# Hand-synchronised five-engine kernel for group norm, 2×2 window attention and a pooled, resized attention branch

A Trainium2 kernel in raw Bass, reviewed for correctness before it was run.

## The reference

~~~python
import numpy as np
import jax
import jax.numpy as jnp
def _softmax(x, axis=-1):
    return jax.nn.softmax(x, axis=axis)
def _gelu(x):
    return jax.nn.gelu(x, approximate=True)
def _silu(x):
    return jax.nn.silu(x)
def _sigmoid(x):
    return jax.nn.sigmoid(x)
def _layernorm(x, axis=-1, eps=1e-05):
    m = jnp.mean(x, axis=axis, keepdims=True)
    v = jnp.var(x, axis=axis, keepdims=True)
    return (x - m) / jnp.sqrt(v + eps)
def _scatter_add(tgt, idx, src, axis=0):
    return tgt.at[idx].add(src)
def _segment_sum(src, seg, n):
    return jax.ops.segment_sum(src, seg, n)
kernel_name = 'mk_conv_preact_d1_conv_nchw512_r4_39bca0'
def setup_inputs(seed: int=0):
    np.random.seed(seed)
    _w = jnp.asarray
    def _rec_inputs():
        import jax
        import jax.numpy as jnp
        _gk = jax.random.key(seed)
        x = -0.000125 + 0.9999 * jax.random.normal(jax.random.fold_in(_gk, 1), (4, 128, 32, 32), jnp.float32)
        return x
    x = _rec_inputs()
    def _L0_conv_setup():
        import jax, jax.numpy as jnp
        import numpy as np
        WS = 2
        NH = 8
        def window_attn(x, Wqkv, bqkv, scale, ws=WS, nh=NH):
            B, H, W, C = x.shape
            hg, wg = (H // ws, W // ws)
            hd = C // nh
            xw = x.reshape(B, hg, ws, wg, ws, C).transpose(0, 1, 3, 2, 4, 5)
            qkv = (xw @ Wqkv + bqkv).reshape(B, hg * wg, ws * ws, 3, nh, hd)
            q, k, v = jnp.transpose(qkv, (3, 0, 1, 4, 2, 5))
            attn = jax.nn.softmax(jnp.einsum('bgnqd,bgnkd->bgnqk', q, k) * scale, axis=-1)
            o = jnp.einsum('bgnqk,bgnkd->bgnqd', attn, v)
            o = o.transpose(0, 1, 3, 2, 4).reshape(B, hg, wg, ws, ws, C)
            return o.transpose(0, 1, 3, 2, 4, 5).reshape(B, H, W, C)
        key = jax.random.key(seed)
        k1, k2, k3, k4, k5 = jax.random.split(key, 5)
        B, C, H, W = (4, 128, 32, 32)
        x = jax.random.normal(k1, (B, C, H, W), dtype=jnp.float32)
        Wqkv = jax.random.normal(k2, (C, 3 * C), dtype=jnp.float32) * 0.02
        bqkv = jax.random.normal(k3, (3 * C,), dtype=jnp.float32) * 0.02
        Wproj = jax.random.normal(k4, (C, C), dtype=jnp.float32) * 0.02
        bproj = jax.random.normal(k5, (C,), dtype=jnp.float32) * 0.02
        return {'x': x, 'Wqkv': Wqkv, 'bqkv': bqkv, 'Wproj': Wproj, 'bproj': bproj}
    _L0_conv_all = _L0_conv_setup()
    _L0_conv_in = {k: v for k, v in _L0_conv_all.items() if k in ('Wqkv', 'bqkv', 'Wproj', 'bproj')}
    del _L0_conv_all
    return {'x': x, 'L0_conv_Wqkv': _L0_conv_in['Wqkv'], 'L0_conv_bqkv': _L0_conv_in['bqkv'], 'L0_conv_Wproj': _L0_conv_in['Wproj'], 'L0_conv_bproj': _L0_conv_in['bproj']}
def reference(x, L0_conv_Wqkv, L0_conv_bqkv, L0_conv_Wproj, L0_conv_bproj):
    import jax
    import jax.numpy as jnp
    def _L0_conv_ref(x, Wqkv, bqkv, Wproj, bproj):
        import jax, jax.numpy as jnp
        import numpy as np
        WS = 2
        NH = 8
        def window_attn(x, Wqkv, bqkv, scale, ws=WS, nh=NH):
            B, H, W, C = x.shape
            hg, wg = (H // ws, W // ws)
            hd = C // nh
            xw = x.reshape(B, hg, ws, wg, ws, C).transpose(0, 1, 3, 2, 4, 5)
            qkv = (xw @ Wqkv + bqkv).reshape(B, hg * wg, ws * ws, 3, nh, hd)
            q, k, v = jnp.transpose(qkv, (3, 0, 1, 4, 2, 5))
            attn = jax.nn.softmax(jnp.einsum('bgnqd,bgnkd->bgnqk', q, k) * scale, axis=-1)
            o = jnp.einsum('bgnqk,bgnkd->bgnqd', attn, v)
            o = o.transpose(0, 1, 3, 2, 4).reshape(B, hg, wg, ws, ws, C)
            return o.transpose(0, 1, 3, 2, 4, 5).reshape(B, H, W, C)
        B, C, H, W = x.shape
        scale = (C // NH) ** (-0.5)
        xr = x.reshape(B, H, W, C)
        g = window_attn(xr, Wqkv, bqkv, scale) @ Wproj + bproj
        l = xr.reshape(B, C, H, W)
        l = l.reshape(B, C, H // 2, 2, W // 2, 2).mean(axis=(3, 5))
        h, w = (H // 2, W // 2)
        l = l.reshape(B, h, w, C)
        l = window_attn(l, Wqkv, bqkv, scale)
        l = l.reshape(B, C, h, w)
        px = jnp.pad(l, ((0, 0), (0, 0), (1, 0), (0, 0)), mode='reflect')
        lx = 0.5 * (px[:, :, :-1, :] + px[:, :, 1:, :])
        py = jnp.pad(l, ((0, 0), (0, 0), (0, 0), (0, 1)), mode='reflect')
        ly = 0.5 * (py[..., :-1] + py[..., 1:])
        l = jax.image.resize(lx + ly, (B, C, H, W), method='bilinear')
        l = l.reshape(B, H, W, C)
        return (g + l).transpose(0, 3, 1, 2)
    def _gn(v, G=32, eps=1e-05):
        B_, C_, H_, W_ = v.shape
        g = v.reshape(B_, G, C_ // G, H_, W_)
        m = jnp.mean(g, axis=(2, 3, 4), keepdims=True)
        s = jnp.var(g, axis=(2, 3, 4), keepdims=True)
        return ((g - m) / jnp.sqrt(s + eps)).reshape(v.shape)
    def _ln_c(v, eps=1e-06):
        m = jnp.mean(v, axis=1, keepdims=True)
        s = jnp.var(v, axis=1, keepdims=True)
        return (v - m) / jnp.sqrt(s + eps)
    def _ln_t(v, eps=1e-05):
        m = jnp.mean(v, axis=-1, keepdims=True)
        s = jnp.var(v, axis=-1, keepdims=True)
        return (v - m) / jnp.sqrt(s + eps)
    def _to_tokens(v):
        B_, C_, H_, W_ = v.shape
        return v.reshape(B_, C_, H_ * W_).transpose(0, 2, 1)
    def _from_tokens(t, like):
        B_, C_, H_, W_ = like.shape
        return t.transpose(0, 2, 1).reshape(B_, C_, H_, W_)
    x = x + _L0_conv_ref(_gn(x), L0_conv_Wqkv, L0_conv_bqkv, L0_conv_Wproj, L0_conv_bproj)
    return x
_drawn_inputs = setup_inputs
def setup_inputs(seed=0):
    import zlib
    import numpy as np
    out = dict(_drawn_inputs(seed))
    spreads = {}
    factors = {'L0_conv_bproj': 2.777}
    for name, (base, spread) in spreads.items():
        noise = np.random.default_rng([zlib.crc32(name.encode()), seed]).standard_normal(out[name].shape)
        drawn = base * np.exp(spread * noise) if base else spread * noise
        out[name] = jnp.asarray(drawn.astype(out[name].dtype))
    for name, factor in factors.items():
        out[name] = (out[name] * factor).astype(out[name].dtype)
    return out
~~~

## The kernel

A first version; none has passed the check yet.

The kernel normalises x per group, runs 2×2 window attention on ten tiles of 128 windows (eight full-resolution, two pooled) and adds the projection, the blurred and resized pooled branch and the residual. Score and value sums over head dimension and keys run on the tensor engine as accumulating fp32 transposes. Products are split between the vector engine (three queries) and GPSIMD (one). Small tensor jobs share one PSUM bank, `job_ps`, in the fixed order `JOBS`, and the statistics of batches 1 to 3 are scheduled inside the pipeline so that tile 0 can start early.

~~~python
from contextlib import ExitStack
import numpy as np
import concourse.bass as bass
from concourse import mybir
ALU = mybir.AluOpType
ACT = mybir.ActivationFunctionType
AX = mybir.AxisListType
F32 = mybir.dt.float32
BF16 = mybir.dt.bfloat16
B, C, H, W = 4, 128, 32, 32
PIX = H * W
P = 128
K = PIX // P
HEADS = 8
HD = C // HEADS
GROUP = 4
EPS = 1e-5
WIN = 4
TILE_W = 128
PAIRS = WIN * WIN
NS = PAIRS * HEADS
SCALE = HD ** -0.5
DVE_QUERIES = 3
POOL_QUERIES = WIN - DVE_QUERIES
HALVES = 2
CH = C // HALVES
TOK = CH * K
PH, PW = H // 2, W // 2
KL = PH * PW // P
TILES = [(0, 0), (0, 1), (None, 0), (1, 0), (1, 1), (None, 1), (2, 0), (2, 1), (3, 0), (3, 1)]
N = len(TILES)
POOLED = [n for n, t in enumerate(TILES) if t[0] is None]
FULL = [n for n, t in enumerate(TILES) if t[0] is not None]
STATS = [(0, 1), (1, 3)]
STEPS = range(-1, N + 1)
EARLY = {0: [("xt", 1, 0), ("xt", 1, 1), ("lt", 0)], 2: [("xt", 2, 0)], 3: [("xt", 2, 1)], 4: [("xt", 3, 0)],
         5: [("xt", 3, 1)]}
LATE = {-1: [("mean", 1), ("var", 1)], 2: [("lt", 1)], 3: [("out", 0)], 4: [("out", 1)], 5: [("out", 3)],
        6: [("out", 4)], 7: [("out", 6)], 8: [("out", 7)], 9: [("out", 8)], 10: [("out", 9)]}
PROLOGUE = [("mean", 0), ("var", 0), ("xt", 0, 0), ("xt", 0, 1)]
JOBS = PROLOGUE + [j for s in STEPS for j in EARLY.get(s, []) + LATE.get(s, [])]
def jobs_of(kinds):
    return [j for j in JOBS if j[0] in kinds]
def resize_blocks():
    def blur(n, front):
        m = np.zeros((n, n))
        for i in range(n):
            other = (i - 1 if i else 1) if front else (i + 1 if i < n - 1 else n - 2)
            m[i, i] += 0.5
            m[i, other] += 0.5
        return m
    def double(n):
        m = np.zeros((2 * n, n))
        for i in range(n):
            m[2 * i, i] += 0.75
            m[2 * i, max(i - 1, 0)] += 0.25
            m[2 * i + 1, i] += 0.75
            m[2 * i + 1, min(i + 1, n - 1)] += 0.25
        return m
    up_y, up_x = double(PH), double(PW)
    r = np.kron(up_y @ blur(PH, True), up_x) + np.kron(up_y, up_x @ blur(PW, False))
    r = r.T.reshape(KL, P, K, P)
    used = [(k, l) for k in range(K) for l in range(KL) if r[l, :, k].any()]
    return used, np.stack([r[l, :, k] for k, l in used], 1).astype(np.float32)
BLOCKS, RESIZE = resize_blocks()
def conv_attention_kernel(nc, x, w_qkv, b_qkv, w_proj, b_proj, resize, out):
    x_dram = x.rearrange("b c h w -> b c (h w)")
    out_dram = out.rearrange("b f h w -> b f (h w)")
    with ExitStack() as ctx:
        def sb(name, shape, dt=F32):
            return ctx.enter_context(nc.sbuf_tensor(name, shape, dt))
        def psum(name):
            return ctx.enter_context(nc.psum_tensor(name, [P, 512], F32))
        def sem(name):
            return ctx.enter_context(nc.semaphore(name))
        ident = sb("ident", [P, P])
        group_mean = sb("group_mean", [P, P])
        ones3 = sb("ones3", [3, P], BF16)
        half_pow = sb("half_pow", [P, B])
        w_sb = sb("w_sb", [P, 3 * C])
        wqk = sb("wqk", [P, 2, C])
        wp_sb = sb("wp_sb", [P, C])
        resize_sb = sb("resize_sb", [P, len(BLOCKS), P])
        bias3 = sb("bias3", [3, 2 * C])
        part = sb("part", [3, 3, 2 * C], BF16)
        rest = sb("rest", [3, 2, 2 * C])
        picked = sb("picked", [3, 2, 2 * C], BF16)
        bias_qk = sb("bias_qk", [3, 2 * C], BF16)
        bias_v = sb("bias_v", [P, 1])
        bias_p = sb("bias_p", [P, 1])
        x_sb = sb("x_sb", [P, B, PIX])
        xn = sb("xn", [P, B, PIX])
        rows2 = sb("rows2", [P, B, H * PW])
        pooled = sb("pooled", [P, B, PH * PW])
        bn = sb("bn", [P, B, 2, 6])
        mv = sb("mv", [P, B, 2])
        gstat = sb("gstat", [P, B, 2])
        dev = sb("dev", [P, B])
        dev2 = sb("dev2", [P, B])
        gvar = sb("gvar", [P, B])
        rstd = sb("rstd", [P, B])
        xt = sb("xt", [P, B, K * C])
        lt = sb("lt", [P, 2, 2 * KL * C])
        ot = sb("ot", [P, N, 512])
        out_sb = sb("out_sb", [P, N, TOK])
        q_sb = sb("q_sb", [P, 2, POOL_QUERIES * C])
        k_sb = sb("k_sb", [P, 2, WIN * C])
        v_sb = sb("v_sb", [P, 2, WIN * C])
        qk = sb("qk", [P, 2, PAIRS * C])
        pv = sb("pv", [P, 2, PAIRS * C])
        st_sb = sb("st_sb", [P, 2, TILE_W])
        row_max = sb("row_max", [P, 2, WIN * HEADS])
        shifted = sb("shifted", [P, 2, NS])
        expd = sb("expd", [P, 2, NS])
        denom = sb("denom", [P, 2, WIN * HEADS])
        inv = sb("inv", [P, 2, WIN * HEADS])
        prob = sb("prob", [P, 2, POOL_QUERIES * WIN * HEADS])
        q_ps = [psum("q_ps0"), psum("q_ps1")]
        k_ps = psum("k_ps")
        v_ps = psum("v_ps")
        sm_ps = [psum("sm_ps0"), psum("sm_ps1")]
        ot_ps = psum("ot_ps")
        job_ps = psum("job_ps")
        ST, SC, PR = slice(0, TILE_W), slice(TILE_W, TILE_W + NS), slice(2 * NS, 2 * NS + DVE_QUERIES * WIN * HEADS)
        x_loaded = [sem(f"x_loaded{b}") for b in range(B)]
        w_loaded, bias_loaded, bv_loaded, bp_loaded, wp_loaded, resize_loaded = (
            sem("w_loaded"), sem("bias_loaded"), sem("bv_loaded"), sem("bp_loaded"), sem("wp_loaded"),
            sem("resize_loaded"))
        out_stored = sem("out_stored")
        consts_set, consts_made = sem("consts_set"), sem("consts_made")
        bias_step, bias_made = sem("bias_step"), sem("bias_made")
        wqk_made = sem("wqk_made")
        bn_done, mv_done, gmean_read, dev_done, dev2_done, gvar_done = (
            sem("bn_done"), sem("mv_done"), sem("gmean_read"), sem("dev_done"), sem("dev2_done"), sem("gvar_done"))
        rstd_done, xn_done, rows_done, pooled_done = sem("rstd_done"), sem("xn_done"), sem("rows_done"), sem("pooled_done")
        qk_made, kq_out, v_made, v_out = sem("qk_made"), sem("kq_out"), sem("v_made"), sem("v_out")
        qk_dve, qk_pool, st_made, st_out, s_made = (
            sem("qk_dve"), sem("qk_pool"), sem("st_made"), sem("st_out"), sem("s_made"))
        max_done, shift_done, exp_done, denom_done, inv_done, prob_done = (
            sem("max_done"), sem("shift_done"), sem("exp_done"), sem("denom_done"), sem("inv_done"), sem("prob_done"))
        pv_dve, pv_pool, ot_made, ot_out = sem("pv_dve"), sem("pv_pool"), sem("ot_made"), sem("ot_out")
        job_made, job_act, job_dve = sem("job_made"), sem("job_act"), sem("job_dve")
        ACT_JOBS = jobs_of(("xt", "lt"))
        DVE_JOBS = jobs_of(("mean", "var", "out"))
        def after_reader(eng, job):
            if job in ACT_JOBS:
                eng.wait_ge(job_act, ACT_JOBS.index(job) + 1)
            else:
                eng.wait_ge(job_dve, DVE_JOBS.index(job) + 1)
        xt_view = xt[:, :, :].rearrange("f b (r s T w) -> f b r s T w", r=2, s=2, T=2)
        xt_rows = xt[:, :, :].rearrange("f b (n g m) -> f b g n m", g=2, m=8)
        job_full = job_ps[:, :].rearrange("f (r s n k2 c4) -> f k2 s n r c4", r=2, s=2, n=16, k2=2)
        ot_full = ot_ps[:, :].rearrange("f (k2 s i r c4) -> f s r i k2 c4", k2=4, s=2, i=8, r=2)
        ident_full = ident[:, :].rearrange("p (a b c) -> p a b c", a=8, b=4)
        ident_chan = ident[:, :].rearrange("p (a b c) -> p a b c", a=16, b=2)
        lt_view = lt[:, :, :].rearrange("f g (r s w) -> f g r s w", r=2, s=2)
        job_pool = job_ps[:, :].rearrange("f (r s b i j) -> f b s i r j", r=2, s=2, b=2, i=8)
        ot_pool = ot_ps[:, :].rearrange("f (b s i r j) -> f s r b i j", b=2, s=2, i=8, r=2)
        ident_pool = ident[:, :].rearrange("p (a b c) -> p a b c", a=2, b=8)
        ident_pchan = ident[:, :].rearrange("p (a b c) -> p a b c", a=8, b=2)
        def tokens(n, r, s):
            b, half = TILES[n]
            return lt_view[:, half, r, s] if b is None else xt_view[:, b, r, s, half]
        def query_key_operands(n, query, queries, i):
            to = qk[:, n % 2, :].rearrange("w (d q k h) -> w q k d h", d=HD, q=WIN, k=WIN)[:, query]
            q = queries[:, i * C:(i + 1) * C].rearrange("w (d h) -> w d h", d=HD).unsqueeze(1)
            keys = k_sb[:, n % 2, :].rearrange("w (k d h) -> w k d h", k=WIN, d=HD)
            return to, q.broadcast_to([P, WIN, HD, HEADS]), keys
        block = ctx.enter_context(nc.Block())
        @block.sync
        def _(sp):
            for b in range(B):
                sp.dma_start(x_sb[:, b, :], x_dram[b]).then_inc(x_loaded[b], 16)
            for i, (_, n) in enumerate(jobs_of(("out",))):
                b, half = TILES[n]
                sp.wait_ge(job_dve, DVE_JOBS.index(("out", n)) + 1)
                sp.dma_start(out_dram[b, :, half * TOK:(half + 1) * TOK], out_sb[:, n, :]).then_inc(out_stored, 16)
            sp.wait_ge(out_stored, 16 * len(FULL))
        @block.gpsimd
        def _(pool):
            nc.gpsimd.memset(ident[:, :], 0.0).then_inc(consts_set, 1)
            nc.gpsimd.memset(group_mean[:, :], 1.0 / GROUP).then_inc(consts_set, 1)
            nc.gpsimd.memset(half_pow[:, :], -0.5).then_inc(consts_set, 1)
            nc.gpsimd.memset(ones3[:, :], 1.0).then_inc(consts_set, 1)
            pool.wait_ge(consts_set, 4)
            nc.gpsimd.affine_select(out=ident[:, :], in_=ident[:, :], compare_op=ALU.not_equal, fill=1.0, base=0,
                                    pattern=[[-1, P]], channel_multiplier=1).then_inc(consts_made, 1)
            gm = group_mean[:, :].rearrange("p (g c) -> p g c", c=GROUP)
            nc.gpsimd.affine_select(out=gm, in_=gm, compare_op=ALU.is_ge, fill=0.0, base=0,
                                    pattern=[[-GROUP, P // GROUP], [0, GROUP]],
                                    channel_multiplier=1).then_inc(consts_set, 1)
            pool.wait_ge(consts_set, 5)
            nc.gpsimd.affine_select(out=gm, in_=gm, compare_op=ALU.is_ge, fill=0.0, base=GROUP - 1,
                                    pattern=[[GROUP, P // GROUP], [0, GROUP]],
                                    channel_multiplier=-1).then_inc(consts_made, 1)
            pool.wait_ge(bias_loaded, 16 * 3)
            pool.wait_ge(consts_made, 2)
            src = bias3[:, :].rearrange("p (a h d) -> p a d h", a=2, h=HEADS)
            steps = 0
            def step(ins):
                nonlocal steps
                steps += 1
                ins.then_inc(bias_step, 1)
                pool.wait_ge(bias_step, steps)
            first = part[:, 0, :].rearrange("p (a d h) -> p a d h", a=2, d=HD)
            r0 = rest[:, 0, :].rearrange("p (a d h) -> p a d h", a=2, d=HD)
            for a in range(2):
                step(nc.gpsimd.tensor_copy(first[:, a], src[:, a]))
                step(nc.gpsimd.tensor_tensor(r0[:, a], src[:, a], first[:, a], ALU.subtract))
            step(nc.gpsimd.tensor_copy(part[:, 1, :], rest[:, 0, :]))
            step(nc.gpsimd.tensor_tensor(rest[:, 1, :], rest[:, 0, :], part[:, 1, :], ALU.subtract))
            step(nc.gpsimd.tensor_copy(part[:, 2, :], rest[:, 1, :]))
            step(nc.gpsimd.tensor_scalar(picked[:, 0, :], part[:, 0, :], ident[0:3, 0:1], None, ALU.mult))
            step(nc.gpsimd.tensor_scalar(picked[:, 1, :], part[:, 1, :], ident[0:3, 1:2], None, ALU.mult))
            step(nc.gpsimd.tensor_tensor(picked[:, 0, :], picked[:, 0, :], picked[:, 1, :], ALU.add))
            step(nc.gpsimd.tensor_scalar(picked[:, 1, :], part[:, 2, :], ident[0:3, 2:3], None, ALU.mult))
            nc.gpsimd.tensor_tensor(bias_qk[:, :], picked[:, 0, :], picked[:, 1, :], ALU.add).then_inc(bias_made, 1)
            def inverse_std(g):
                b0, nb = STATS[g]
                pool.wait_ge(gvar_done, g + 1)
                nc.gpsimd.tensor_tensor(rstd[:, b0:b0 + nb], gvar[:, b0:b0 + nb], half_pow[:, b0:b0 + nb],
                                        ALU.pow).then_inc(rstd_done, 1)
            def average_pool(b):
                pool.wait_ge(xn_done, b + 1)
                pix = xn[:, b, :].rearrange("c (y x s) -> c s y x", s=2, x=PW)
                nc.gpsimd.tensor_tensor(rows2[:, b, :].rearrange("c (y x) -> c y x", x=PW), pix[:, 0], pix[:, 1],
                                        ALU.add).then_inc(rows_done, 1)
                pool.wait_ge(rows_done, b + 1)
                row = rows2[:, b, :].rearrange("c (y s x) -> c s y x", s=2, x=PW)
                nc.gpsimd.tensor_tensor(pooled[:, b, :].rearrange("c (y x) -> c y x", x=PW), row[:, 0], row[:, 1],
                                        ALU.add).then_inc(pooled_done, 1)
            def query_key(n):
                pool.wait_ge(kq_out, 2 * (n + 1))
                if n >= 2:
                    pool.wait_ge(st_made, n - 1)
                for i in range(POOL_QUERIES):
                    ins = nc.gpsimd.tensor_tensor(*query_key_operands(n, DVE_QUERIES + i, q_sb[:, n % 2, :], i),
                                                  ALU.mult)
                ins.then_inc(qk_pool, 1)
            def prob_value(n):
                pool.wait_ge(prob_done, 2 * (n + 1))
                pool.wait_ge(v_out, n + 1)
                if n >= 2:
                    pool.wait_ge(ot_made, n - 1)
                o = pv[:, n % 2, :].rearrange("w (q kh d) -> w q kh d", q=WIN, d=HD)[:, DVE_QUERIES:]
                p = prob[:, n % 2, :].rearrange("w (q kh) -> w q kh", q=POOL_QUERIES)
                v = v_sb[:, n % 2, :].rearrange("w (kh d) -> w kh d", d=HD)
                for i in range(POOL_QUERIES):
                    ins = nc.gpsimd.tensor_tensor(o[:, i], p[:, i].unsqueeze(2).broadcast_to([P, WIN * HEADS, HD]), v,
                                                  ALU.mult)
                ins.then_inc(pv_pool, 1)
            inverse_std(0)
            inverse_std(1)
            query_key(0)
            average_pool(0)
            average_pool(1)
            for n in range(N):
                if n + 1 < N:
                    query_key(n + 1)
                if n < 2:
                    average_pool(n + 2)
                prob_value(n)
        @block.scalar
        def _(act):
            act.dma_start(w_sb[:, :], w_qkv).then_inc(w_loaded, 16)
            for i in range(3):
                act.dma_start(bias3[i:i + 1, :], b_qkv[0:2 * C].rearrange("(a n) -> a n", a=1)).then_inc(bias_loaded, 16)
            act.dma_start(bias_v[:, :], b_qkv[2 * C:3 * C].rearrange("(p a) -> p a", a=1)).then_inc(bv_loaded, 16)
            act.dma_start(bias_p[:, :], b_proj.rearrange("(p a) -> p a", a=1)).then_inc(bp_loaded, 16)
            act.dma_start(wp_sb[:, :], w_proj).then_inc(wp_loaded, 16)
            act.dma_start(resize_sb[:, :, :], resize).then_inc(resize_loaded, 16)
            act.wait_ge(w_loaded, 16)
            for a in range(2):
                nc.scalar.copy(wqk[:, a, :].rearrange("c (d h) -> c d h", d=HD),
                               w_sb[:, a * C:(a + 1) * C].rearrange("c (h d) -> c d h", h=HEADS)).then_inc(wqk_made, 1)
            def read_job(job):
                act.wait_ge(job_made, JOBS.index(job) + 1)
                if job[0] == "xt":
                    _, b, half = job
                    nc.scalar.copy(xt_rows[:, b, half], job_ps[:, :].rearrange("f (n m) -> f n m", m=8)
                                   ).then_inc(job_act, 1)
                else:
                    nc.scalar.mul(lt[:, job[1], :], job_ps[:, :], 0.25).then_inc(job_act, 1)
            def queries_keys_out(n):
                act.wait_ge(qk_made, n + 1)
                if n >= 2:
                    act.wait_ge(qk_dve, n - 1)
                    act.wait_ge(qk_pool, n - 1)
                nc.scalar.copy(q_sb[:, n % 2, :], q_ps[n % 2][:, DVE_QUERIES * C:]).then_inc(kq_out, 1)
                nc.scalar.copy(k_sb[:, n % 2, :], k_ps[:, :]).then_inc(kq_out, 1)
            def values_out(n):
                act.wait_ge(v_made, n + 1)
                if n >= 2:
                    act.wait_ge(pv_dve, n - 1)
                    act.wait_ge(pv_pool, n - 1)
                nc.scalar.copy(v_sb[:, n % 2, :], v_ps[:, :]).then_inc(v_out, 1)
            def scores_t_out(n):
                act.wait_ge(st_made, n + 1)
                if n >= 2:
                    act.wait_ge(s_made, n - 1)
                nc.scalar.copy(st_sb[:, n % 2, :], sm_ps[n % 2][:, ST]).then_inc(st_out, 1)
            def exponent(n):
                act.wait_ge(shift_done, n + 1)
                if n >= 2:
                    act.wait_ge(prob_done, 2 * (n - 1))
                nc.scalar.activation(expd[:, n % 2, :], shifted[:, n % 2, :], ACT.Exp, scale=SCALE).then_inc(exp_done, 1)
            def attention_out(n):
                act.wait_ge(ot_made, n + 1)
                nc.scalar.activation(ot[:, n, :], ot_ps[:, :], ACT.Identity, bias=bias_v[:, 0:1]).then_inc(ot_out, 1)
            for job in PROLOGUE:
                if job in ACT_JOBS:
                    read_job(job)
            act.wait_ge(bv_loaded, 16)
            for s in [-2] + list(STEPS):
                if 0 <= s < N:
                    exponent(s)
                if 0 <= s - 1:
                    attention_out(s - 1)
                for job in EARLY.get(s, []):
                    read_job(job)
                if s + 2 < N:
                    queries_keys_out(s + 2)
                if 0 <= s + 1 < N:
                    scores_t_out(s + 1)
                if s + 2 < N:
                    values_out(s + 2)
                for job in LATE.get(s, []):
                    if job in ACT_JOBS:
                        read_job(job)
        @block.vector
        def _(dve):
            def batch_stats(g):
                b0, nb = STATS[g]
                for b in range(b0, b0 + nb):
                    dve.wait_ge(x_loaded[b], 16)
                    for i in range(2):
                        nc.vector.bn_stats(bn[:, b, i, :], x_sb[:, b, i * 512:(i + 1) * 512]).then_inc(bn_done, 1)
                for b in range(b0, b0 + nb):
                    dve.wait_ge(bn_done, 2 * (b + 1))
                    nc.vector.bn_aggr(mv[:, b, :], bn[:, b, :, :].rearrange("p i s -> p (i s)")).then_inc(mv_done, 1)
            def spread(g):
                b0, nb = STATS[g]
                bs = slice(b0, b0 + nb)
                dve.wait_ge(job_made, JOBS.index(("mean", g)) + 1)
                dve.wait_ge(mv_done, b0 + nb)
                nc.vector.tensor_copy(gstat[:, bs, :], job_ps[:, 0:2 * nb].rearrange("p (b s) -> p b s", s=2)
                                      ).then_inc(job_dve, 1)
                dve.wait_ge(job_dve, DVE_JOBS.index(("mean", g)) + 1)
                nc.vector.tensor_tensor(dev[:, bs], mv[:, bs, 0], gstat[:, bs, 0], ALU.subtract).then_inc(dev_done, 1)
                dve.wait_ge(dev_done, g + 1)
                nc.vector.tensor_tensor(dev2[:, bs], dev[:, bs], dev[:, bs], ALU.mult).then_inc(dev2_done, 1)
            def variance(g):
                b0, nb = STATS[g]
                bs = slice(b0, b0 + nb)
                dve.wait_ge(job_made, JOBS.index(("var", g)) + 1)
                nc.vector.scalar_tensor_tensor(out=gvar[:, bs], in0=job_ps[:, 0:nb], scalar=EPS, in1=gstat[:, bs, 1],
                                               op0=ALU.add, op1=ALU.add).then_inc(job_dve, 1)
                dve.wait_ge(job_dve, DVE_JOBS.index(("var", g)) + 1)
                nc.vector.tensor_copy(dev[:, bs], gvar[:, bs]).then_inc(gvar_done, 1)
            def normalise(g):
                b0, nb = STATS[g]
                dve.wait_ge(rstd_done, g + 1)
                for b in range(b0, b0 + nb):
                    nc.vector.tensor_scalar(xn[:, b, :], x_sb[:, b, :], gstat[:, b, 0:1], rstd[:, b:b + 1],
                                            ALU.subtract, ALU.mult).then_inc(xn_done, 1)
            def query_key(n):
                dve.wait_ge(kq_out, 2 * (n + 1))
                if n >= 2:
                    dve.wait_ge(st_made, n - 1)
                for i in range(DVE_QUERIES):
                    ins = nc.vector.tensor_tensor(*query_key_operands(n, i, q_ps[n % 2][:, :], i), ALU.mult)
                ins.then_inc(qk_dve, 1)
            def by_key(ap):
                return ap.rearrange("w (q k h) -> w q k h", q=WIN, k=WIN)
            def by_head(ap):
                return ap.rearrange("w (q h) -> w q h", q=WIN)
            def shift(n):
                dve.wait_ge(s_made, n + 1)
                sc = sm_ps[n % 2][:, SC]
                nc.vector.tensor_reduce(by_head(row_max[:, n % 2, :]),
                                        sc.rearrange("w (q k h) -> w q h k", q=WIN, k=WIN), AX.X,
                                        ALU.max).then_inc(max_done, 1)
                dve.wait_ge(max_done, n + 1)
                if n >= 2:
                    dve.wait_ge(exp_done, n - 1)
                nc.vector.tensor_tensor(by_key(shifted[:, n % 2, :]), by_key(sc),
                                        by_head(row_max[:, n % 2, :]).unsqueeze(2).broadcast_to([P, WIN, WIN, HEADS]),
                                        ALU.subtract).then_inc(shift_done, 1)
            def divide(n):
                dve.wait_ge(exp_done, n + 1)
                e = expd[:, n % 2, :]
                nc.vector.tensor_reduce(by_head(denom[:, n % 2, :]),
                                        e.rearrange("w (q k h) -> w q h k", q=WIN, k=WIN), AX.X,
                                        ALU.add).then_inc(denom_done, 1)
                dve.wait_ge(denom_done, n + 1)
                nc.vector.reciprocal(inv[:, n % 2, :], denom[:, n % 2, :]).then_inc(inv_done, 1)
                dve.wait_ge(inv_done, n + 1)
                if n >= 2:
                    dve.wait_ge(pv_pool, n - 1)
                by_q = by_head(inv[:, n % 2, :]).unsqueeze(2).broadcast_to([P, WIN, WIN, HEADS])
                nc.vector.tensor_tensor(prob[:, n % 2, :].rearrange("w (q k h) -> w q k h", q=POOL_QUERIES, k=WIN),
                                        by_key(e)[:, DVE_QUERIES:], by_q[:, DVE_QUERIES:],
                                        ALU.mult).then_inc(prob_done, 1)
                nc.vector.tensor_tensor(sm_ps[n % 2][:, PR].rearrange("w (q k h) -> w q k h", q=DVE_QUERIES, k=WIN),
                                        by_key(e)[:, 0:DVE_QUERIES], by_q[:, 0:DVE_QUERIES],
                                        ALU.mult).then_inc(prob_done, 1)
            def prob_value(n):
                dve.wait_ge(prob_done, 2 * (n + 1))
                dve.wait_ge(v_out, n + 1)
                if n >= 2:
                    dve.wait_ge(ot_made, n - 1)
                rows = WIN * HEADS
                o = pv[:, n % 2, :].rearrange("w (q kh d) -> w q kh d", q=WIN, d=HD)[:, 0:DVE_QUERIES]
                p = sm_ps[n % 2][:, PR].rearrange("w (q kh) -> w q kh", q=DVE_QUERIES)
                v = v_sb[:, n % 2, :].rearrange("w (kh d) -> w kh d", d=HD)
                nc.vector.tensor_tensor(o, p.unsqueeze(3).broadcast_to([P, DVE_QUERIES, rows, HD]),
                                        v.unsqueeze(1).broadcast_to([P, DVE_QUERIES, rows, HD]),
                                        ALU.mult).then_inc(pv_dve, 1)
            def result(n):
                b, half = TILES[n]
                dve.wait_ge(job_made, JOBS.index(("out", n)) + 1)
                order = "f (c k) -> f k c"
                nc.vector.scalar_tensor_tensor(
                    out=out_sb[:, n, :].rearrange(order, k=K), in0=job_ps[:, :].rearrange("f (k c) -> f k c", k=K),
                    scalar=bias_p[:, 0:1], in1=x_sb[:, b, half * TOK:(half + 1) * TOK].rearrange(order, k=K),
                    op0=ALU.add, op1=ALU.add).then_inc(job_dve, 1)
            batch_stats(0)
            spread(0)
            variance(0)
            normalise(0)
            batch_stats(1)
            spread(1)
            variance(1)
            query_key(0)
            normalise(1)
            dve.wait_ge(bp_loaded, 16)
            for s in range(N + 1):
                if s < N:
                    shift(s)
                if s + 1 < N:
                    query_key(s + 1)
                if s < N:
                    divide(s)
                    prob_value(s)
                for job in LATE.get(s, []):
                    if job[0] == "out":
                        result(job[1])
        @block.tensor
        def _(pe):
            def job_begins(job):
                j = JOBS.index(job)
                if j:
                    after_reader(pe, JOBS[j - 1])
            def do_job(job):
                job_begins(job)
                kind = job[0]
                if kind == "mean":
                    b0, nb = STATS[job[1]]
                    pe.wait_ge(mv_done, b0 + nb)
                    ins = nc.tensor.matmul(job_ps[:, 0:2 * nb], group_mean[:, :],
                                           mv[:, b0:b0 + nb, :].rearrange("p b s -> p (b s)"), start=True, stop=True)
                elif kind == "var":
                    b0, nb = STATS[job[1]]
                    pe.wait_ge(dev2_done, job[1] + 1)
                    ins = nc.tensor.matmul(job_ps[:, 0:nb], group_mean[:, :], dev2[:, b0:b0 + nb], start=True,
                                           stop=True)
                elif kind == "xt":
                    _, b, half = job
                    pe.wait_ge(xn_done, b + 1)
                    for i in range(4):
                        k = 4 * half + i
                        ins = nc.tensor.matmul(job_full[:, i // 2, i % 2], xn[:, b, k * P:(k + 1) * P], ident_chan,
                                               is_transpose=True, start=True, stop=True, skip_group_check=True)
                elif kind == "lt":
                    g = job[1]
                    pe.wait_ge(pooled_done, 2 * (g + 1))
                    for i in range(2):
                        for k in range(KL):
                            ins = nc.tensor.matmul(job_pool[:, i, k], pooled[:, 2 * g + i, k * P:(k + 1) * P],
                                                   ident_pchan, is_transpose=True, start=True, stop=True,
                                                   skip_group_check=True)
                else:
                    n = job[1]
                    b, half = TILES[n]
                    low = POOLED[b // 2]
                    pe.wait_ge(ot_out, max(n, low) + 1)
                    nc.tensor.matmul(job_ps[:, :], wp_sb[:, :], ot[:, n, :], start=True, stop=False)
                    lo = ot[:, low, :].rearrange("f (b l c) -> f b l c", b=2, l=KL)
                    for i, (k, l) in enumerate(BLOCKS):
                        ins = nc.tensor.matmul(job_ps[:, k * CH:(k + 1) * CH], resize_sb[:, i, :],
                                               lo[:, b % 2, l, half * CH:(half + 1) * CH], start=False,
                                               stop=(i == len(BLOCKS) - 1), skip_group_check=True)
                ins.then_inc(job_made, 1)
            def queries_keys(n):
                if n >= 2:
                    pe.wait_ge(qk_dve, n - 1)
                if n >= 1:
                    pe.wait_ge(kq_out, 2 * n)
                b, half = TILES[n]
                if b is None:
                    pe.wait_ge(job_act, ACT_JOBS.index(("lt", half)) + 1)
                else:
                    pe.wait_ge(job_act, ACT_JOBS.index(("xt", b, 1)) + 1)
                for a, bank in ((0, q_ps[n % 2]), (1, k_ps)):
                    nc.tensor.matmul(bank[:, :].rearrange("w (q f) -> w q f", q=WIN), ones3[:, :],
                                     bias_qk[:, a * C:(a + 1) * C].unsqueeze(1).broadcast_to([3, WIN, C]),
                                     start=True, stop=False, skip_group_check=True)
                for r in range(2):
                    for s in range(2):
                        at = (2 * r + s) * C
                        for a, bank in ((0, q_ps[n % 2]), (1, k_ps)):
                            ins = nc.tensor.matmul(bank[:, at:at + C], tokens(n, r, s), wqk[:, a, :], start=False,
                                                   stop=True, skip_group_check=True)
                ins.then_inc(qk_made, 1)
            def values(n):
                if n >= 1:
                    pe.wait_ge(v_out, n)
                for r in range(2):
                    for s in range(2):
                        at = (2 * r + s) * C
                        ins = nc.tensor.matmul(v_ps[:, at:at + C], tokens(n, r, s), w_sb[:, 2 * C:3 * C],
                                               start=True, stop=True, skip_group_check=True)
                ins.then_inc(v_made, 1)
            def sum_scores(n):
                pe.wait_ge(qk_dve, n + 1)
                pe.wait_ge(qk_pool, n + 1)
                if n >= 2:
                    pe.wait_ge(pv_dve, n - 1)
                for d in range(HD):
                    ins = nc.tensor.matmul(sm_ps[n % 2][:, ST], qk[:, n % 2, d * NS:(d + 1) * NS], ident[:, :], is_transpose=True,
                                           start=(d == 0), stop=(d == HD - 1))
                ins.then_inc(st_made, 1)
            def turn_scores(n):
                pe.wait_ge(st_out, n + 1)
                nc.tensor.transpose(sm_ps[n % 2][:, SC], st_sb[:, n % 2, :], ident[:, :]).then_inc(s_made, 1)
            def sum_values(n):
                pe.wait_ge(pv_dve, n + 1)
                pe.wait_ge(pv_pool, n + 1)
                if n >= 1:
                    pe.wait_ge(ot_out, n)
                dst, eye = (ot_pool, ident_pool) if TILES[n][0] is None else (ot_full, ident_full)
                pv_n = pv[:, n % 2, :].rearrange("w (q k f) -> w q k f", q=WIN, k=WIN)
                for r in range(2):
                    for s in range(2):
                        for k in range(WIN):
                            ins = nc.tensor.matmul(dst[:, s, r], pv_n[:, 2 * r + s, k], eye, is_transpose=True,
                                                   start=(k == 0), stop=(k == WIN - 1), skip_group_check=True)
                ins.then_inc(ot_made, 1)
            pe.wait_ge(consts_made, 2)
            for job in PROLOGUE:
                do_job(job)
            pe.wait_ge(wqk_made, 2)
            pe.wait_ge(bias_made, 1)
            queries_keys(0)
            pe.wait_ge(w_loaded, 16)
            values(0)
            for s in STEPS:
                if 0 <= s - 1:
                    sum_values(s - 1)
                if s == min(t for t in LATE if any(j[0] == "out" for j in LATE[t])):
                    pe.wait_ge(wp_loaded, 16)
                    pe.wait_ge(resize_loaded, 16)
                for job in EARLY.get(s, []):
                    do_job(job)
                if s + 2 < N:
                    queries_keys(s + 2)
                if 0 <= s + 1 < N:
                    sum_scores(s + 1)
                if s + 2 < N:
                    values(s + 2)
                if 0 <= s + 1 < N:
                    turn_scores(s + 1)
                for job in LATE.get(s, []):
                    do_job(job)
def kernel(**inputs):
    import concourse.bacc as bacc
    from concourse.bass_utils import run_bass_kernel_spmd
    nc = bacc.Bacc("TRN2", target_bir_lowering=False, num_devices=1)
    names = ["x", "L0_conv_Wqkv", "L0_conv_bqkv", "L0_conv_Wproj", "L0_conv_bproj"]
    arrays = {f"in_{name}": np.ascontiguousarray(inputs[name]) for name in names}
    arrays["in_resize"] = RESIZE
    args = [nc.dram_tensor(name, a.shape, F32, kind="ExternalInput").ap() for name, a in arrays.items()]
    args.append(nc.dram_tensor("out_0", (B, C, H, W), F32, kind="ExternalOutput").ap())
    conv_attention_kernel(nc, *args)
    r = run_bass_kernel_spmd(nc, [arrays], core_ids=[0])
    return r.results[0]["out_0"]
~~~

## The check

The check is the build for the chip, then a run in the instruction-level simulator with its race detector on. The run must end, and the outputs must be finite and agree with the reference within bounds. The ways it can end:

A. it passes
B. a data race: two accesses to the same memory (SBUF, PSUM or DRAM) that nothing orders, a PSUM bank conflict among them
C. a semaphore race: a wait that different increments can meet, or an increment or clear that is not ordered with a wait and can change what the wait sees
D. deadlock or hang: instructions wait on each other for ever, whether the build finds the cycle, the simulator stops, or the run times out
E. NaN or inf turns up in an output or on the way
F. wrong values: finite, but they differ from the reference by more than the check allows
G. a read of memory that was never written or still holds another tile's data, or an access out of bounds
H. the build refuses the kernel: no space, an operand or instruction that the hardware rules do not allow, or a check of the builder such as low-precision accumulation
I. the chip stops the program with an error

## The review, before the run

**Order between engines at the start (least trust).** `JOBS` begins mean0, var0, xt(0,0), xt(0,1). `LATE[-1]` then supplies `("mean", 1), ("var", 1)` at indices 4 and 5.

In step s = -1 the tensor engine runs, in program order:
- `queries_keys(1)`
- `sum_scores(0)`
- `values(1)`
- `turn_scores(0)`
- the LATE jobs mean1 and var1

`sum_scores(0)` opens with `pe.wait_ge(qk_dve, n + 1)` and `pe.wait_ge(qk_pool, n + 1)`, both for 1. At that point four jobs have been issued, so `job_made` can reach 4 and no more.

The vector engine runs `batch_stats(1)`, `spread(1)`, `variance(1)`, and only then `query_key(0)`. `spread(1)` waits `job_made >= JOBS.index(("mean", 1)) + 1`, which is 5. The only increment of `qk_dve` is in `query_key`, behind that wait. So the tensor engine needs `qk_dve` = 1 before it issues mean1, and the vector engine needs mean1 before it raises `qk_dve`.

GPSIMD closes a second cycle. `inverse_std(1)` stands before `query_key(0)` and waits `gvar_done >= 2`. That value comes from `variance(1)`, which needs var1, also behind `sum_scores(0)`. Moving `query_key(0)` earlier on the vector engine alone would therefore not be enough.

No other engine raises these semaphores. The scalar engine stops in `scores_t_out(0)` on `st_made >= 1`. Sync stops on `job_dve >= 5`.

**What runs before that point.**
- Constants: `consts_set` is awaited at 4 and then 5, and the tensor engine waits `consts_made >= 2`. Safe.
- Bias split: each GPSIMD step waits on its own `bias_step`. The three DMAs are awaited at 48. Safe.
- `job_ps`: `job_begins` waits for the previous job's reader. The order of jobs on each reader matches `ACT_JOBS` and `DVE_JOBS`. Safe.
- Statistics of batch 0: mv, gstat, dev, dev2, gvar and rstd each have a completion wait before the next read. Safe.
- `q_ps[1]` and `k_ps` for tile 1: `kq_out >= 2` covers the copies of tile 0. Safe.

**Steady state, had it been reached.**
- `sm_ps[n % 2]`: the regions are columns 0–127, 128–255 and 256–351. `sum_scores(n)` waits `pv_dve >= n - 1`, so the last vector read of that bank two tiles earlier is over. The score copy, second transpose and vector read are chained by `st_out` and `s_made`.
- qk, pv, k_sb, v_sb, prob, expd and shifted: every reuse two tiles later has a wait on its reader at n - 1, or 2(n - 1) where two increments are made per tile.
- `ot_ps`: `ot_out >= n` precedes each rewrite. Within it, four groups run one after another, so a later start clears no open sum.
- `ot` and `out_sb` have one slot per tile.

**Layouts.** Token = 8c + k and feature = pixel mod 128. The views `job_full`, `xt_rows`, `ot_full`, `job_pool` and `ot_pool` reproduce window order i·16 + kk·4 + c4, or b·64 + i·8 + j for the pooled tiles. The resize matrix has 10 nonzero blocks; its reflect and edge rows match the reference.

**Space and operands.** SBUF comes to about 170 KiB per partition against about 208 usable. PSUM uses exactly 8 banks and the semaphores number about 48. No GPSIMD operand is in PSUM, and each vector instruction has at most one PSUM tensor input. The Trainium skill's PSUM page limits the no-accumulate rule for transposes to 1- and 2-byte elements, so the fp32 sums are plausible. `ALU.pow` on GPSIMD and the flattened `bn_aggr` input are small builder risks.

**Numerics.** The row maximum is subtracted before exp, and the bias in three bf16 parts is near fp32. Nothing here should give NaN.

Chances: A 1%, B 1%, C 1%, D 92%, E 0.5%, F 1%, G 0.5%, H 2.5%, I 0.5%.

Forecast: D.

## The result

The version deadlocked.

~~~text
DeadlockException: Deadlock detected!
simulate(): machine quiescent with 20 timeline(s) still parked — deadlock:
  core 0 I-114: parked on SemWait { wait: SyncWait { sync_type: semaphore, id: 121, ant_name: Some("gvar_done"), wait_mode: sem_ge_imm, wait_value: Some(2), wait_reg: None }, receive_overhead_ns: 35 }
  core 0 I-116: parked on DeviceAcquire { device: Engine { engine: Pool, component: WAIT_STAGE }, role: OTHER, parts: DeviceParts { mask: 65535, mode: 0 } }
  core 0 I-118: parked on DeviceAcquire { device: Engine { engine: Pool, component: WAIT_STAGE }, role: OTHER, parts: DeviceParts { mask: 65535, mode: 0 } }
  core 0 I-120: parked on DeviceAcquire { device: Engine { engine: Pool, component: WAIT_STAGE }, role: OTHER, parts: DeviceParts { mask: 65535, mode: 0 } }
  core 0 I-122: parked on DeviceAcquire { device: Engine { engine: Pool, component: WAIT_STAGE }, role: OTHER, parts: DeviceParts { mask: 65535, mode: 0 } }
  core 0 I-124: parked on DeviceAcquire { device: Engine { engine: Pool, component: WAIT_STAGE }, role: OTHER, parts: DeviceParts { mask: 65535, mode: 0 } }
  core 0 I-126: parked on DeviceAcquire { device: Engine { engine: Pool, component: WAIT_STAGE }, role: OTHER, parts: DeviceParts { mask: 65535, mode: 0 } }
  core 0 I-128: parked on DeviceAcquire { device: Engine { engine: Pool, component: WAIT_STAGE }, role: OTHER, parts: DeviceParts { mask: 65535, mode: 0 } }
  core 0 I-130: parked on DeviceAcquire { device: Engine { engine: Pool, component: WAIT_STAGE }, role: OTHER, parts: DeviceParts { mask: 65535, mode: 0 } }
  core 0 I-224: parked on SemWait { wait: SyncWait { sync_type: semaphore, id: 132, ant_name: Some("st_made"), wait_mode: sem_ge_imm, wait_value: Some(1), wait_reg: None }, receive_overhead_ns: 8 }
  core 0 I-226: parked on DeviceAcquire { device: Engine { engine: Activation, component: WAIT_STAGE }, role: OTHER, parts: DeviceParts { mask: 65535, mode: 0 } }
  core 0 I-228: parked on DeviceAcquire { device: Engine { engine: Activation, component: WAIT_STAGE }, role: OTHER, parts: DeviceParts { mask: 65535, mode: 0 } }
  core 0 I-230: parked on DeviceAcquire { device: Engine { engine: Activation, component: WAIT_STAGE }, role: OTHER, parts: DeviceParts { mask: 65535, mode: 0 } }
  core 0 I-232: parked on DeviceAcquire { device: Engine { engine: Activation, component: WAIT_STAGE }, role: OTHER, parts: DeviceParts { mask: 65535, mode: 0 } }
  core 0 I-234: parked on DeviceAcquire { device: Engine { engine: Activation, component: WAIT_STAGE }, role: OTHER, parts: DeviceParts { mask: 65535, mode: 0 } }
[cut]
~~~

## The repair

A later version passed the same check. Against the failing version:

~~~diff
--- before.py
+++ after.py
@@ -33,9 +33,9 @@
 FULL = [n for n, t in enumerate(TILES) if t[0] is not None]
 STATS = [(0, 1), (1, 3)]
 STEPS = range(-1, N + 1)
-EARLY = {0: [("xt", 1, 0), ("xt", 1, 1), ("lt", 0)], 2: [("xt", 2, 0)], 3: [("xt", 2, 1)], 4: [("xt", 3, 0)],
+EARLY = {-1: [("mean", 1), ("var", 1)], 0: [("xt", 1, 0), ("xt", 1, 1), ("lt", 0)], 2: [("xt", 2, 0)], 3: [("xt", 2, 1)], 4: [("xt", 3, 0)],
          5: [("xt", 3, 1)]}
-LATE = {-1: [("mean", 1), ("var", 1)], 2: [("lt", 1)], 3: [("out", 0)], 4: [("out", 1)], 5: [("out", 3)],
+LATE = {2: [("lt", 1)], 3: [("out", 0)], 4: [("out", 1)], 5: [("out", 3)],
         6: [("out", 4)], 7: [("out", 6)], 8: [("out", 7)], 9: [("out", 8)], 10: [("out", 9)]}
 PROLOGUE = [("mean", 0), ("var", 0), ("xt", 0, 0), ("xt", 0, 1)]
 JOBS = PROLOGUE + [j for s in STEPS for j in EARLY.get(s, []) + LATE.get(s, [])]
@@ -317,7 +317,8 @@
                 if 0 <= s - 1:
                     attention_out(s - 1)
                 for job in EARLY.get(s, []):
-                    read_job(job)
+                    if job in ACT_JOBS:
+                        read_job(job)
                 if s + 2 < N:
                     queries_keys_out(s + 2)
                 if 0 <= s + 1 < N:
@@ -484,12 +485,13 @@
                     b, half = TILES[n]
                     low = POOLED[b // 2]
                     pe.wait_ge(ot_out, max(n, low) + 1)
-                    nc.tensor.matmul(job_ps[:, :], wp_sb[:, :], ot[:, n, :], start=True, stop=False)
+                    nc.tensor.matmul(job_ps[:, :], wp_sb[:, :], ot[:, n, :], start=True, stop=True,
+                                     skip_group_check=True)
                     lo = ot[:, low, :].rearrange("f (b l c) -> f b l c", b=2, l=KL)
                     for i, (k, l) in enumerate(BLOCKS):
                         ins = nc.tensor.matmul(job_ps[:, k * CH:(k + 1) * CH], resize_sb[:, i, :],
                                                lo[:, b % 2, l, half * CH:(half + 1) * CH], start=False,
-                                               stop=(i == len(BLOCKS) - 1), skip_group_check=True)
+                                               stop=True, skip_group_check=True)
                 ins.then_inc(job_made, 1)
             def queries_keys(n):
                 if n >= 2:
@@ -504,7 +506,7 @@
                 for a, bank in ((0, q_ps[n % 2]), (1, k_ps)):
                     nc.tensor.matmul(bank[:, :].rearrange("w (q f) -> w q f", q=WIN), ones3[:, :],
                                      bias_qk[:, a * C:(a + 1) * C].unsqueeze(1).broadcast_to([3, WIN, C]),
-                                     start=True, stop=False, skip_group_check=True)
+                                     start=True, stop=True, skip_group_check=True)
                 for r in range(2):
                     for s in range(2):
                         at = (2 * r + s) * C
~~~

## Which parts matter

Each of these was run through the same check:

- the repair without its part at lines 492 to 492 (from `stop=(i == len(BLOCKS) - 1), skip_group_check=True)`) of the failing version: passed the check
- the repair without its part at lines 507 to 507 (from `start=True, stop=False, skip_group_check=True)`) of the failing version: passed the check
- only the part of the repair at lines 36 to 38 (from `EARLY = {0: [("xt", 1, 0), ("xt", 1, 1), ("lt", 0)], 2: [("xt", 2, 0)]`) of the failing version: failed with a data race ("PsumBankConflict: PSUM bank conflict (core 0): DVE READ(job_ps) and the earlier Activation READ(job_ps) both use PSUM bank 7, partitions 0-31, and nothing orders them: the earlier instruction is Activation instruction #16 and engine DVE is only synchronized with Activation instructions through #12. Two engines may not access one 2048-byte PSUM bank within the same 32-partition quadrant at the same time, reads included and whether or not their bytes overlap (here partitions 0-127 on Activation and 0-127 on DVE): the bank is one single-ported RAM per parti")
- the repair without its part at lines 320 to 320 (from `read_job(job)`) of the failing version: failed with a data race ("PsumBankConflict: PSUM bank conflict (core 0): DVE READ(job_ps) and the earlier Activation READ(job_ps) both use PSUM bank 7, partitions 0-31, and nothing orders them: the earlier instruction is Activation instruction #16 and engine DVE is only synchronized with Activation instructions through #12. Two engines may not access one 2048-byte PSUM bank within the same 32-partition quadrant at the same time, reads included and whether or not their bytes overlap (here partitions 0-127 on Activation and 0-127 on DVE): the bank is one single-ported RAM per parti")
- only the part of the repair at lines 320 to 320 (from `read_job(job)`) of the failing version: deadlocked, as before
- only the part of the repair at lines 487 to 487 (from `nc.tensor.matmul(job_ps[:, :], wp_sb[:, :], ot[:, n, :], start=True, s`) of the failing version: deadlocked, as before

## Why

**The fault.** The statistics of batches 1 to 3 are finished by two tensor-engine jobs, and the failing version schedules them with `LATE = {-1: [("mean", 1), ("var", 1)], ...`. `PROLOGUE` holds four jobs, so in `JOBS` mean 1 has index 4 and var 1 index 5. The reader of mean 1 therefore waits for `job_made` to reach 5.

Code order on three engines closes the cycle.

- **Tensor engine.** Trip s = -1 is the first of `STEPS`. Its body issues `queries_keys(1)`, `sum_scores(0)`, `values(1)`, `turn_scores(0)` and only then the LATE jobs. `sum_scores(0)` begins with `pe.wait_ge(qk_dve, n + 1)` and `pe.wait_ge(qk_pool, n + 1)`, both for 1. Only the four prologue jobs stand before it, so `job_made` stops at 4.
- **Vector engine.** The order is `batch_stats(1)`, `spread(1)`, `variance(1)`, `query_key(0)`. `spread(1)` waits for `job_made` 5. The first increment of `qk_dve` comes after it, in `query_key(0)`.
- **GPSIMD.** `inverse_std(1)` stands before `query_key(0)`. It waits for `gvar_done` 2, which `variance(1)` raises after var 1. The first increment of `qk_pool` comes after that.

The tensor engine thus waits for `qk_dve` and `qk_pool` ahead of mean 1. The vector engine waits for mean 1 ahead of `qk_dve`, and GPSIMD waits for the result of var 1 ahead of `qk_pool`.

**The message.** I-114, parked on `gvar_done` with wait value 2, is `inverse_std(1)`; only `inverse_std` waits on that semaphore, and its other call waits for 1. I-224, parked on `st_made` with wait value 1 ahead of the queued Activation instructions, is `scores_t_out(0)`. It is a victim, since `sum_scores(0)` never issues its matmuls. The printed part stops before any tensor or vector line, so those two positions follow from the code.

**What cures it.** The change at lines 36 to 38 moves both jobs to `EARLY[-1]`, ahead of `sum_scores(0)` in the same trip. Their indices stay 4 and 5. Mean 1 waits for `job_act` 2, the read of the last prologue job, and for `mv_done` 4, which `batch_stats(1)` raises before `spread(1)`. Var 1 needs `dev2_done` 2, which `spread(1)` raises. The vector engine and GPSIMD can then reach their `query_key(0)`. With only this part the run did not end in the deadlock; a PSUM bank conflict on `job_ps` ended it instead.

Line 320 is the necessary companion. The scalar engine's EARLY loop called `read_job(job)` for every job, while its LATE loop filters with `if job in ACT_JOBS`. Unfiltered, mean 1 and var 1 fall into the `else` branch, `nc.scalar.mul(lt[:, job[1], :], job_ps[:, :], 0.25)`. The scalar engine then reads `job_ps` after the same `job_made` count as the vector engine, and it also adds to `job_act` out of turn. The repair without this part fails with the same conflict. This part alone still deadlocks.

Together the two parts change the order of the work and keep out the wrong read that the move would otherwise add. They do not merely quiet the check.

**The other lines.** The `stop` flags at 492 and 507 play no part in the deadlock, and the repair passed without either one. Leaving out both at once was not run. Line 487 alone still deadlocks, so it is not this cure.

**Not settled.** No run shows the repair without line 487, nor lines 36 to 38 with 320 alone. Whether 487 prevents a later fault in the out job is therefore open. Moving `query_key(0)` ahead of the work for batches 1 to 3 on both the vector engine and GPSIMD looks like another way out (not run).

## On a chip

The kernel would hang on a chip as well: the cycle lies in semaphore waits that each engine meets in its own program order, and no other code raises those semaphores. This rests on the code and on the Trainium skill's "Debugging Trainium Hangs" page, which gives an unsatisfiable set of semaphore waits as a cause of hangs at the kernel level.

## The review in hindsight

The review forecast the deadlock and named its cause. The deciding step was to list trip s = -1 of the tensor engine in program order and count: "At that point four jobs have been issued, so `job_made` can reach 4 and no more." It set that against the 5 that `spread(1)` awaits ahead of the only increment of `qk_dve`.

It also found the second cycle through `inverse_std(1)`. Its prediction that the scalar engine stops in `scores_t_out(0)` on `st_made >= 1` matches I-224, and the wait on `gvar_done >= 2` matches I-114. The deciding argument has no flaw that the runs show.

The steady-state section does not discuss the stop flags of the out job, which the repair changes at lines 487 and 492. The runs shown do not say whether line 487 matters.

## What to carry to other kernels

When a small job is slotted into a software-pipelined loop, write out the first trip of each engine in program order. Check that no wait placed ahead of the job needs something that the job's own reader produces later. Do this for every engine the job feeds: here both the vector engine and GPSIMD held their share of the products behind it. When a job moves to another slot, check every engine's loop over that slot: the move alone exchanged the deadlock for a PSUM bank conflict, because one reader loop did not filter by owner.
